# A change to a kernel

A Trainium2 kernel in raw Bass for eight cores. Each change is traced through the code before it is run; then its result is given, and at the end why.

## The kernel

This version passes the check below. Parts that the changes do not touch are left out, as marked.

~~~python
from contextlib import ExitStack
import concourse.bass as bass
from concourse import mybir
F32 = mybir.dt.float32
F32R = mybir.dt.float32r
I32 = mybir.dt.int32
U32 = mybir.dt.uint32
ALU = mybir.AluOpType
ACT = mybir.ActivationFunctionType
AX = mybir.AxisListType.X
B, NUM_NUM, NUM_CAT, VOCAB = 2048, 13, 26, 1250
E, L, H = 64, 3, 2
F = NUM_NUM + NUM_CAT
D = E // H
SCALE = float(D) ** -0.5
P = 128
CORES = 8
PER_CORE = B // CORES
J = 3
T = 2
G = 2
TOK = J * F
QROWS = T * F
GROUP = T * J
GROUPS = -(-PER_CORE // GROUP)
CHUNKS = -(-GROUPS // G)
PAIRS = CHUNKS // 2
COLS = CHUNKS * G * T
MAIN = 17
SAMPLES = G * J
MAIN_ROWS = MAIN * SAMPLES
REST_ROWS = (NUM_CAT - MAIN) * SAMPLES
REST_ODD = P // 2
REST_ALL = REST_ODD + REST_ROWS
CAT_COLS = MAIN_ROWS + REST_ROWS
NUM_ROWS = NUM_NUM * SAMPLES
MAIN_IDX, REST_IDX = CHUNKS * T, PAIRS * T
PARTS = -(-GROUPS * J // P)
ROWS = -(-GROUPS * J // PARTS)
AHEAD, PAST = 3, 4
STEPS = range(-AHEAD, CHUNKS + PAST)
def groups_in(c):
    return min(G, GROUPS - c * G)
def recsys_attention(nc, num, cat, tables, w_key, w_val, wres_t, w_fin, b_fin, out):
    with ExitStack() as ctx:
        def sb(name, shape, dt=F32):
            return ctx.enter_context(nc.sbuf_tensor(name, shape, dt))
        def bank(name):
            return ctx.enter_context(nc.psum_tensor(name, [P, 512], F32))
        def sem(name):
            return ctx.enter_context(nc.semaphore(name))
        def each_layer(name, layers=L):
            return [sem(f"{name}{n}") for n in range(layers)]
# ... lines 54 to 67 left out
        res_parts = [sb(f"res_{part}", [P, L - 1, T, E], F32R) for part in ("hi", "lo")]
        out_parts = [sb(f"out_{part}", [P, H, T, F], F32R) for part in ("hi", "lo")]
        fin_b = sb("fin_b", [ROWS, 1])
        ident = sb("ident", [P, P])
        same = sb("same", [P, J])
        halves = sb("halves", [P, T])
        idx = MAIN_IDX + REST_IDX
        cat_sb = sb("cat_sb", [P, idx + 2], I32)
        cat_all = sb("cat_all", [P, idx + 2])
        cat_f, main_base, rest_base = cat_all[:, 0:idx], cat_all[:, idx:idx + 1], cat_all[:, idx + 1:]
        neg_f = sb("neg_f", [P, idx])
        row_main = sb("row_main", [P, CHUNKS, T], U32)
        row_rest = sb("row_rest", [P, PAIRS, T], U32)
        num_in = sb("num_in", [NUM_ROWS, CHUNKS * T + 2 * E])
        num_sb, num_w, num_b = num_in[:, 0:CHUNKS * T], num_in[:, CHUNKS * T:CHUNKS * T + E], num_in[:, CHUNKS * T + E:]
        tok_main = sb("tok_main", [MAIN_ROWS, CHUNKS, T, E])
        tok_rest = sb("tok_rest", [REST_ALL, PAIRS, T, E])
        tok_num = sb("tok_num", [NUM_ROWS, 2, T, E])
        tok_mul = sb("tok_mul", [NUM_ROWS, T, E])
        x_hi = [sb(f"x_hi{n}", [P, G, TOK], F32R) for n in range(L)]
        x_lo = [sb(f"x_lo{n}", [P, G, TOK], F32R) for n in range(L)]
        x_diag = [sb(f"x_diag{n}", [P, G, J, T, F]) for n in range(L)]
        x_end = sb("x_end", [P, G, J, F])
        keys = [sb(f"keys{n}", [P, G, J, H, F]) for n in range(L)]
        vals = [sb(f"vals{n}", [TOK, G, T, H, E]) for n in range(L - 1)]
        probs = [sb(f"probs{n}", [QROWS, G, H, J, F]) for n in range(L)]
        top = [sb(f"top{n}", [QROWS, G, J, H]) for n in range(L)]
        den = [sb(f"den{n}", [QROWS, G, H, J]) for n in range(L)]
        inv = [sb(f"inv{n}", [QROWS, G, H, J]) for n in range(L)]
        mix = [sb(f"mix{n}", [TOK, G * H, J, T, F]) for n in range(L - 1)]
        worth = sb("worth", [QROWS, H, G, J, F])
        gain = sb("gain", [QROWS, H, G, J, F])
        skip = sb("skip", [P, G, J, F])
        num_h = sb("num_h", [QROWS, H, G, J])
        part_h = sb("part_h", [QROWS, H, G, J])
        partial = sb("partial", [QROWS, CHUNKS * G, J])
        partial_skip = sb("partial_skip", [P, CHUNKS * G, J])
        z, size, ez, y = [sb(name, [ROWS, PARTS * T]) for name in ("z", "size", "ez", "y")]
        ps_key, ps_s, ps_t = bank("ps_key"), bank("ps_s"), bank("ps_t")
        ps_val, ps_worth = bank("ps_val"), bank("ps_worth")
        ps_y = [bank(f"ps_y{n}") for n in range(L - 1)]
        ps_x = bank("ps_x")
        kq_loaded = sem("kq_loaded")
        vo_loaded = sem("vo_loaded")
        res_loaded = sem("res_loaded")
        num_loaded = sem("num_loaded")
        fin_loaded = sem("fin_loaded")
        cat_loaded = sem("cat_loaded")
        res_zeroed = sem("res_zeroed")
        blank = sem("blank")
        masks_made = sem("masks_made")
        key_prod = sem("key_prod")
        val_prod = sem("val_prod")
        out_prod = sem("out_prod")
# ... lines 122 to 126 left out
        parts_made = sem("parts_made")
        idx_step = sem("idx_step")
        mul_done = sem("mul_done")
        num_ready = sem("num_ready")
        main_in = [sem(f"main_in{k}") for k in range(4)]
        rest_in = [sem(f"rest_in{k}") for k in range(2)]
        x_turned = sem("x_turned")
# ... lines 134 to 158 left out
        y_step = sem("y_step")
        written = sem("written")
        tab_rows = tables.rearrange("c v e -> (c v) e")
        mix_t = ps_t[0:TOK, :].rearrange("p (n q) -> p n q", q=P)
        last_l = L - 1
        KEYS_MADE, VALS_MADE, RES_MADE, OUT_MADE = 1, 2, 3, 4
        def chunks_at(i):
            return [i - lag if 0 <= i - lag < CHUNKS else None for lag in range(-AHEAD, PAST + 1)]
        def even(ng):
            return ng * TOK + ng * TOK % 2
        with nc.Block() as block:
            @block.sync
            def _(sp):
                sp.dma_start(cat_sb[:], cat).then_inc(cat_loaded, 16)
                sp.dma_start(val_in[:], w_val).then_inc(vo_loaded, 16)
                sp.dma_start(fin_in[:], w_fin).then_inc(fin_loaded, 16)
                sp.wait_ge(res_zeroed, 1)
                for t in range(T):
                    sp.dma_start(res_w[E * t:E * (t + 1), :, t, :], wres_t.rearrange("l i o -> i l o")).then_inc(res_loaded, 16)
                sp.wait_ge(y_step, 6)
                sp.dma_start(out, y[:]).then_inc(written, 16)
                sp.wait_ge(written, 16)
            @block.gpsimd
            def _(pool):
                def gather_main(c, t):
                    if c >= 4:
                        pool.wait_ge(x_turned, c - 3)
                    pool.indirect_dma_start(
                        out=tok_main[:, c, t, :], out_offset=None, in_=tab_rows,
                        in_offset=bass.IndirectOffsetOnAxis(ap=row_main[0:MAIN_ROWS, c, t:t + 1], axis=0),
                    ).then_inc(main_in[c % 4], 16)
                def gather_rest(m, t):
                    if m >= 2:
                        pool.wait_ge(x_turned, 2 * m - 3)
                    pool.indirect_dma_start(
                        out=tok_rest[:, m, t, :], out_offset=None, in_=tab_rows,
                        in_offset=bass.IndirectOffsetOnAxis(ap=row_rest[0:REST_ALL, m, t:t + 1], axis=0),
                    ).then_inc(rest_in[m % 2], 16)
                def gather_next(i, k):
                    m, odd = (i + 3) // 2, (i + 3) % 2
                    if 1 <= m < PAIRS:
                        if odd == 0:
                            if k < 2:
                                gather_main(2 * m, k)
                            else:
                                gather_rest(m, 0)
                        elif k == 0:
                            gather_rest(m, 1)
                        else:
                            gather_main(2 * m + 1, k - 1)
                def multiply_numbers(c):
                    if c:
                        pool.wait_ge(num_ready, c)
                    nc.gpsimd.tensor_tensor(
                        tok_mul[:], num_w.unsqueeze(1).to_broadcast([NUM_ROWS, T, E]),
                        num_sb[:, c * T:(c + 1) * T].unsqueeze(2).to_broadcast([NUM_ROWS, T, E]),
                        ALU.mult).then_inc(mul_done, 1)
                def add_bias(c):
                    pool.wait_ge(mul_done, c + 1)
                    if c >= 2:
                        pool.wait_ge(x_turned, c - 1)
                    nc.gpsimd.tensor_tensor(tok_num[:, c % 2], tok_mul[:],
                                            num_b.unsqueeze(1).to_broadcast([NUM_ROWS, T, E]), ALU.add).then_inc(num_ready, 1)
                def multiply_skip(c):
                    pool.wait_ge(diag_ready[last_l], c + 1)
                    if c:
                        pool.wait_ge(skip_summed, c)
                    ng = groups_in(c)
                    nc.gpsimd.tensor_tensor(skip[:, 0:ng].rearrange("p g j f -> p (g j) f"),
                                            x_end[:, 0:ng].rearrange("p g j f -> p (g j) f"),
                                            skip_w[:].unsqueeze(1).to_broadcast([P, ng * J, F]), ALU.mult).then_inc(skip_ready, 1)
                def multiply_worth(c):
                    pool.wait_ge(val_ready[last_l], c + 1)
                    pool.wait_ge(exp_ready[last_l], c + 1)
                    if c:
                        pool.wait_ge(num_done, c)
                    ng = groups_in(c)
                    nc.gpsimd.tensor_tensor(gain[:, :, 0:ng].rearrange("p h g j k -> p h g (j k)"),
                                            probs[last_l][:, 0:ng].rearrange("p g h j k -> p h g (j k)"),
                                            worth[:, :, 0:ng].rearrange("p h g j k -> p h g (j k)"), ALU.mult).then_inc(gain_ready, 1)
                nc.gpsimd.memset(res_w[:], 0.0).then_inc(res_zeroed, 1)
                nc.gpsimd.memset(ident[:], 0.0)
                nc.gpsimd.memset(same[:], 1.0).then_inc(blank, 1)
                pool.wait_ge(blank, 1)
                nc.gpsimd.affine_select(out=ident[:], in_=ident[:], compare_op=ALU.not_equal, fill=1.0, base=0,
                                        pattern=[[-1, P]], channel_multiplier=1)
                nc.gpsimd.affine_select(out=same[:], in_=same[:], compare_op=ALU.is_ge, fill=0.0, base=0,
                                        pattern=[[-F, J]], channel_multiplier=1).then_inc(blank, 1)
                pool.wait_ge(blank, 2)
                nc.gpsimd.affine_select(out=same[:], in_=same[:], compare_op=ALU.is_ge, fill=0.0, base=F - 1,
                                        pattern=[[F, J]], channel_multiplier=-1)
                for x in x_diag:
                    last = nc.gpsimd.memset(x[:], 0.0)
                last.then_inc(masks_made, 1)
                pool.wait_ge(idx_step, 5)
                for t in range(T):
                    gather_main(0, t)
                pool.wait_ge(idx_step, 6)
                for t in range(T):
                    gather_rest(0, t)
                pool.wait_ge(num_loaded, 16)
                multiply_numbers(0)
                add_bias(0)
                for t in range(T):
                    gather_main(1, t)
                for i in STEPS:
# ... lines 265 to 272 left out
                    if this is not None:
                        pool.wait_ge(sub_ready[0], this + 1)
                    gather_next(i, 2)
                    if past2 is not None:
                        multiply_worth(past2)
                for k in range(4):
                    pool.wait_ge(main_in[k], 16 * T * len(range(k, CHUNKS, 4)))
                for k in range(2):
                    pool.wait_ge(rest_in[k], 16 * T * len(range(k, PAIRS, 2)))
            @block.tensor
            def _(pe):
                def turn(c):
                    m, rest = c // 2, slice(c % 2 * REST_ODD, c % 2 * REST_ODD + REST_ROWS)
                    pe.wait_ge(main_in[c % 4], 16 * T * (c // 4 + 1))
                    pe.wait_ge(rest_in[m % 2], 16 * T * (m // 2 + 1))
                    pe.wait_ge(num_ready, c + 1)
                    if c:
                        pe.wait_ge(diag_ready[0], c)
                    nc.tensor.transpose(ps_x[:, 0:MAIN_ROWS], tok_main[:, c].rearrange("p t e -> p (t e)"),
                                        ident[0:MAIN_ROWS, 0:MAIN_ROWS])
                    nc.tensor.transpose(ps_x[:, MAIN_ROWS:CAT_COLS], tok_rest[rest, m].rearrange("p t e -> p (t e)"),
                                        ident[rest, rest])
                    nc.tensor.transpose(ps_x[:, CAT_COLS:CAT_COLS + NUM_ROWS], tok_num[:, c % 2].rearrange("p t e -> p (t e)"),
                                        ident[0:NUM_ROWS, 0:NUM_ROWS]).then_inc(x_turned, 1)
                def by_parts(out, w_parts, x_parts, stop=True):
                    for k, (w, x) in enumerate(((0, 0), (0, 1), (1, 0))):
                        last = nc.tensor.matmul(out, w_parts[w], x_parts[x], start=(k == 0), stop=(stop and k == 2), skip_group_check=True)
                    return last
                def flat(parts, *at):
                    names = "abcd"[:len(parts[0].shape) - 1 - len(at)]
                    return [x[(slice(None), *at)].rearrange(f"p {' '.join(names)} -> p ({' '.join(names)})") for x in parts]
                def x_parts(n, ng):
                    return [x[:].rearrange("p g x -> p (g x)")[:, 0:even(ng)] for x in (x_hi[n], x_lo[n])]
                def project_keys(n, c):
                    ng = groups_in(c)
                    high, low = x_parts(n, ng)
                    pe.wait_ge(hi_ready[n], c + 1)
# ... lines 310 to 318 left out
                def project_values(n, c):
                    for g in range(groups_in(c)):
                        last = by_parts(ps_val[0:TOK, g * T * H * E:(g + 1) * T * H * E], (x_hi[n][:, g, :], x_lo[n][:, g, :]),
                                        flat(val_parts, n))
                    last.then_inc(val_done[n], 1)
                def project_worth(c):
                    ng = groups_in(c)
                    for h in range(H):
                        last = by_parts(ps_worth[0:QROWS, h * G * TOK:h * G * TOK + even(ng)], flat(out_parts, h), x_parts(last_l, ng))
                    last.then_inc(val_done[last_l], 1)
                def turn_probs(n, c):
                    for g in range(groups_in(c)):
                        for h in range(H):
                            k = (g * H + h) * P
                            last = nc.tensor.transpose(ps_t[0:TOK, k:k + QROWS], probs[n][:, g, h, :, :].rearrange("p j k -> p (j k)"),
                                                       ident[0:QROWS, 0:QROWS])
                    last.then_inc(t_done[n], 1)
                def score(n, c):
                    for g in range(groups_in(c)):
                        for j in range(J):
                            k = (g * J + j) * H * F
                            last = nc.tensor.matmul(ps_s[0:QROWS, k:k + H * F], x_diag[n][:, g, j, :, :].rearrange("p t q -> p (t q)"),
                                                    keys[n][:, g, j, :, :].rearrange("p h k -> p (h k)"),
                                                    start=True, stop=True, skip_group_check=True)
                    last.then_inc(s_done[n], 1)
                def skip_into(n, c):
                    ng = groups_in(c)
                    by_parts(ps_y[n][:, 0:even(ng)], flat(res_parts, n), x_parts(n, ng), stop=False)
                def mix_values(n, c):
                    for g in range(groups_in(c)):
                        for h in range(H):
                            for t in range(T):
                                last = nc.tensor.matmul(ps_y[n][E * t:E * (t + 1), g * TOK:(g + 1) * TOK], vals[n][:, g, t, h, :],
                                                        mix[n][:, g * H + h, :, t, :],
                                                        start=False, stop=(h == H - 1), skip_group_check=True)
                    last.then_inc(y_done[n], 1)
                def wait(s, count):
                    if count > 0:
                        pe.wait_ge(s, count)
# ... lines 358 to 365 left out
                for h, ps in enumerate((ps_val, ps_worth)):
# ... lines 367 to 370 left out
                    nc.tensor.matmul(ps[0:E, (L - 1) * E:L * E], wo_sb[rows, L - 1, :], wv_sb[rows, L - 1, 0, :],
                                     start=True, stop=True, skip_group_check=True).then_inc(val_prod, 1)
                pe.wait_ge(masks_made, 1)
                turn(0)
# ... lines 375 to 379 left out
                nc.tensor.matmul(ps_s[:, H * F:(H + 1) * F], wres_sb, fin_w,
                                 start=True, stop=True, skip_group_check=True).then_inc(out_prod, 1)
                keys_taken = values_taken = turned_taken = (None, 0)
                scores_taken = (out_kept, 1)
                for i in STEPS:
# ... lines 385 to 451 left out
                    if this is not None:
                        pe.wait_ge(val_ready[0], this + 1)
                        pe.wait_ge(mix_ready[0], this + 1)
                        mix_values(0, this)
                pe.wait_ge(fin_done, CHUNKS)
                pe.wait_ge(diag_ready[0], CHUNKS)
                for part in range(PARTS):
                    rows = slice(part * ROWS, (part + 1) * ROWS)
                    for x, ones in ((partial, same[0:QROWS, 0:T]), (partial_skip, halves[:])):
                        last = nc.tensor.matmul(ps_x[0:ROWS, part * T:(part + 1) * T], x[:].rearrange("p s j -> p (s j)")[:, rows], ones,
                                                start=(x is partial), stop=(x is partial_skip), skip_group_check=True)
                last.then_inc(z_done, 1)
            @block.scalar
            def _(act):
                def copy(to, of):
                    return nc.scalar.activation(to, of, ACT.Copy)
                def tokens(ng, rows):
                    return ps_x[rows, 0:G * TOK].rearrange("p (f g j) -> p g j f", g=G, j=J)[:, 0:ng]
                def sums(n, ng, rows):
                    return ps_y[n - 1][rows, 0:ng * TOK].rearrange("p (g j f) -> p g j f", g=ng, j=J)
                def take_high(n, ng, x):
                    copy(x_hi[n][:, 0:ng].rearrange("p g (j f) -> p g j f", j=J), x).then_inc(hi_ready[n], 1)
                def take_halves(n, ng, xs):
                    for t, x in enumerate(xs):
                        last = copy(x_diag[n][E * t:E * (t + 1), 0:ng, :, t, :], x)
                    last.then_inc(diag_ready[n], 1)
                half_rows = [slice(E * t, E * (t + 1)) for t in range(T)]
                def take_x_high(c):
                    ng = groups_in(c)
                    act.wait_ge(x_turned, c + 1)
                    take_high(0, ng, tokens(ng, slice(0, P)))
                def take_x_halves(c):
                    ng = groups_in(c)
                    act.wait_ge(lo_ready[0], c + 1)
                    take_halves(0, ng, [tokens(ng, rows) for rows in half_rows])
                def take_y_high(n, c):
                    ng = groups_in(c)
                    act.wait_ge(y_done[n], c + 1)
                    take_high(n + 1, ng, sums(n + 1, ng, slice(0, P)))
                def take_y_halves(n, c):
                    ng = groups_in(c)
                    act.wait_ge(lo_ready[n + 1], c + 1)
                    if n + 1 == last_l:
                        if c:
                            act.wait_ge(skip_ready, c)
                        copy(x_end[:, 0:ng], sums(n + 1, ng, slice(0, P)))
                    take_halves(n + 1, ng, [sums(n + 1, ng, rows) for rows in half_rows])
                def take_keys(n, c):
                    ng = groups_in(c)
                    act.wait_ge(key_done[n], c + 1)
                    copy(keys[n][:, 0:ng].rearrange("p g j h k -> p h (g j) k"),
                         ps_key[:, 0:H * G * TOK].rearrange("p (h n k) -> p h n k", h=H, k=F)[:, :, 0:ng * J]).then_inc(key_ready[n], 1)
                def take_values(n, c):
                    ng = groups_in(c)
                    act.wait_ge(val_done[n], c + 1)
                    copy(vals[n][:, 0:ng].rearrange("p g t h e -> p (g t h e)"), ps_val[0:TOK, 0:ng * T * H * E]).then_inc(val_ready[n], 1)
                def take_worth(c):
                    ng = groups_in(c)
                    act.wait_ge(val_done[last_l], c + 1)
                    if c:
                        act.wait_ge(gain_ready, c)
                    copy(worth[:, :, 0:ng].rearrange("p h g j k -> p h (g j k)"),
                         ps_worth[0:QROWS, 0:H * G * TOK].rearrange("p (h x) -> p h x", h=H)[:, :, 0:ng * TOK]).then_inc(val_ready[last_l], 1)
                def spread(n, c, js=range(J)):
                    k = groups_in(c) * H
                    act.wait_ge(t_done[n], c + 1)
                    for j in js:
                        last = nc.scalar.activation(mix[n][:, 0:k, j, :, :].rearrange("p n t q -> p n (t q)"), mix_t[:, 0:k, 0:QROWS],
                                                    ACT.Copy, scale=same[0:TOK, j:j + 1])
                    if j == J - 1:
                        last.then_inc(mix_ready[n], 1)
                def exponentials(n, c):
                    ng = groups_in(c)
                    act.wait_ge(sub_ready[n], c + 1)
                    nc.scalar.activation(probs[n][:, 0:ng], probs[n][:, 0:ng], ACT.Exp, scale=SCALE).then_inc(exp_ready[n], 1)
                act.dma_start(key_in[:], w_key).then_inc(kq_loaded, 16)
                act.dma_start(num_in[:], num).then_inc(num_loaded, 16)
                act.dma_start(fin_b[:], b_fin).then_inc(fin_loaded, 16)
                act.wait_ge(key_kept, H)
# ... lines 531 to 581 left out
            def _(dve):
                def sums(n, c):
                    ng = groups_in(c)
                    dve.wait_ge(exp_ready[n], c + 1)
                    nc.vector.tensor_reduce(den[n][:, 0:ng], probs[n][:, 0:ng], AX, ALU.add).then_inc(den_ready[n], 1)
                def invert(n, c):
                    ng = groups_in(c)
                    dve.wait_ge(den_ready[n], c + 1)
                    nc.vector.reciprocal(inv[n][:, 0:ng], den[n][:, 0:ng]).then_inc(inv_ready[n], 1)
                def probabilities(n, c):
                    k = groups_in(c) * H * J
                    dve.wait_ge(inv_ready[n], c + 1)
                    whole = probs[n][:].rearrange("p g h j k -> p (g h j) k")[:, 0:k]
                    nc.vector.tensor_tensor(whole, whole,
                                            inv[n][:].rearrange("p g h j -> p (g h j)")[:, 0:k].unsqueeze(2).to_broadcast([QROWS, k, F]),
                                            ALU.mult).then_inc(p_ready[n], 1)
                def maxima(n, c):
                    dve.wait_ge(s_done[n], c + 1)
                    for g in range(groups_in(c)):
                        nc.vector.tensor_reduce(top[n][:, g].rearrange("p j h -> p (j h)"),
                                                ps_s[0:QROWS, g * J * H * F:(g + 1) * J * H * F].rearrange("p (r k) -> p r k", k=F),
                                                AX, ALU.max).then_inc(top_ready[n], 1)
                def subtract(n, c):
                    for g in range(groups_in(c)):
                        dve.wait_ge(top_ready[n], c * G + (g + 1))
                        last = nc.vector.tensor_tensor(
                            probs[n][:, g].rearrange("p h j k -> p j h k"),
                            ps_s[0:QROWS, g * J * H * F:(g + 1) * J * H * F].rearrange("p (j h k) -> p j h k", j=J, h=H),
                            top[n][:, g].unsqueeze(3).to_broadcast([QROWS, J, H, F]), ALU.subtract)
                    last.then_inc(sub_ready[n], 1)
                def low_part(n, c):
                    ng = groups_in(c)
                    dve.wait_ge(hi_ready[n], c + 1)
                    if n:
                        whole = ps_y[n - 1][:, 0:ng * TOK].rearrange("p (g j f) -> p g j f", g=ng, j=J)
                    else:
                        whole = ps_x[:, 0:G * TOK].rearrange("p (f g j) -> p g j f", g=G, j=J)[:, 0:ng]
                    nc.vector.tensor_tensor(x_lo[n][:, 0:ng].rearrange("p g (j f) -> p g j f", j=J), whole,
                                            x_hi[n][:, 0:ng].rearrange("p g (j f) -> p g j f", j=J), ALU.subtract).then_inc(lo_ready[n], 1)
                def skip_logits(c):
                    ng = groups_in(c)
                    dve.wait_ge(skip_ready, c + 1)
                    nc.vector.tensor_reduce(partial_skip[:, c * G:c * G + ng, :].rearrange("p g j -> p (g j)"),
                                            skip[:, 0:ng].rearrange("p g j f -> p (g j) f"), AX, ALU.add).then_inc(skip_summed, 1)
                def head_logits(c):
                    ng = groups_in(c)
                    dve.wait_ge(gain_ready, c + 1)
                    nc.vector.tensor_reduce(num_h[:, :, 0:ng], gain[:, :, 0:ng], AX, ALU.add).then_inc(num_done, 1)
                def head_means(c):
                    ng = groups_in(c)
                    dve.wait_ge(inv_ready[last_l], c + 1)
                    dve.wait_ge(num_done, c + 1)
                    nc.vector.tensor_tensor(part_h[:, :, 0:ng], num_h[:, :, 0:ng], inv[last_l][:, 0:ng].rearrange("p g h j -> p h g j"),
                                            ALU.mult).then_inc(part_done, 1)
                def add_heads(c):
                    ng = groups_in(c)
                    dve.wait_ge(part_done, c + 1)
                    nc.vector.tensor_tensor(partial[:, c * G:c * G + ng, :], part_h[:, 0, 0:ng], part_h[:, 1, 0:ng],
                                            ALU.add).then_inc(fin_done, 1)
                for x in (key_w, val_w, out_w, halves):
                    nc.vector.memset(x[:], 0.0)
                dve.wait_ge(cat_loaded, 16)
                nc.vector.tensor_copy(cat_all[:], cat_sb[:]).then_inc(idx_step, 1)
                dve.wait_ge(idx_step, 1)
                nc.vector.tensor_scalar(neg_f[:], cat_f, 0.0, float(VOCAB), ALU.is_lt, ALU.mult).then_inc(idx_step, 1)
                dve.wait_ge(idx_step, 2)
                nc.vector.tensor_tensor(neg_f[:], cat_f, neg_f[:], ALU.add).then_inc(idx_step, 1)
                dve.wait_ge(idx_step, 3)
                nc.vector.tensor_scalar(cat_f, neg_f[:], 0.0, float(VOCAB - 1), ALU.max, ALU.min).then_inc(idx_step, 1)
                dve.wait_ge(idx_step, 4)
                nc.vector.tensor_scalar(row_main[:].rearrange("p c t -> p (c t)"), cat_f[:, 0:MAIN_IDX], main_base, None,
                                        ALU.add).then_inc(idx_step, 1)
                nc.vector.tensor_scalar(row_rest[:].rearrange("p m t -> p (m t)"), cat_f[:, MAIN_IDX:], rest_base, None,
                                        ALU.add).then_inc(idx_step, 1)
                for x in (partial, partial_skip):
                    nc.vector.memset(x[:, GROUPS:, :], 0.0)
                for t in range(T):
                    nc.vector.memset(halves[E * t:E * (t + 1), t:t + 1], 1.0)
                for h, ps in enumerate((ps_key, ps_t)):
                    dve.wait_ge(key_prod, h + 1)
                    for t in range(T):
                        half = slice(E * t, E * (t + 1))
                        last = nc.vector.tensor_copy(key_w[half, :, h, t, :], ps[half, 0:L * E].rearrange("p (n x) -> p n x", n=L))
                    last.then_inc(key_kept, 1)
                for h, ps in enumerate((ps_val, ps_worth)):
                    dve.wait_ge(val_prod, h + 1)
                    for t in range(T):
                        half = slice(E * t, E * (t + 1))
                        last = nc.vector.tensor_copy(val_w[half, :, t, h, :], ps[half, 0:(L - 1) * E].rearrange("p (n x) -> p n x", n=L - 1))
                    last.then_inc(val_kept, 1)
                for h, ps in enumerate((ps_val, ps_worth)):
                    last = nc.vector.tensor_copy(mixed_w[:, h, :, :], ps[0:E, (L - 1) * E:L * E].unsqueeze(1).to_broadcast([E, T, E]))
                last.then_inc(mixed_kept, 1)
                def low_weights(k, whole, parts):
                    dve.wait_ge(hi_made, k)
                    nc.vector.tensor_tensor(parts[1][:], whole[:], parts[0][:], ALU.subtract).then_inc(parts_made, 1)
                low_weights(KEYS_MADE, key_w, key_parts)
                low_part(0, 0)
                low_weights(VALS_MADE, val_w, val_parts)
                dve.wait_ge(out_prod, 1)
                for t in range(T):
                    half = slice(E * t, E * (t + 1))
# ... lines 684 to 687 left out
                for i in STEPS:
# ... lines 689 to 722 left out
                    if ahead1:
                        low_part(0, ahead1)
                dve.wait_ge(fin_loaded, 16 * 2)
                dve.wait_ge(z_done, 1)
                nc.vector.tensor_scalar(z[:], ps_x[0:ROWS, 0:PARTS * T], fin_b[:, 0:1], None, ALU.add).then_inc(y_step, 1)
                dve.wait_ge(y_step, 1)
                nc.vector.scalar_tensor_tensor(out=size[:], in0=z[:], scalar=-1.0, in1=z[:], op0=ALU.mult, op1=ALU.max).then_inc(y_step, 1)
                dve.wait_ge(e_done, 1)
                nc.vector.tensor_scalar(y[:], ez[:], 1.0, None, ALU.add).then_inc(y_step, 1)
                nc.vector.scalar_tensor_tensor(out=z[:], in0=z[:], scalar=0.0, in1=ez[:], op0=ALU.is_ge,
                                               op1=ALU.max).then_inc(y_step, 1)
                dve.wait_ge(y_step, 3)
                nc.vector.reciprocal(size[:], y[:]).then_inc(y_step, 1)
                dve.wait_ge(y_step, 5)
                nc.vector.tensor_tensor(y[:], z[:], size[:], ALU.mult).then_inc(y_step, 1)
def kernel(**inputs):
    import numpy as np
    import concourse.bacc as bacc
    from concourse.bass_utils import run_bass_kernel_spmd as run
    a = {k.removeprefix("L0_rec_"): np.asarray(v) for k, v in inputs.items()}
    order = np.minimum(np.arange(COLS * J), PER_CORE - 1)
    def by_category(x):
        rows = x[order].reshape(CHUNKS, G, T, J, NUM_CAT).transpose(4, 1, 3, 0, 2).reshape(CAT_COLS, CHUNKS, T)
        main, rest = np.zeros((P, CHUNKS, T), np.int32), np.zeros((P, PAIRS, T), np.int32)
        main[:MAIN_ROWS] = rows[:MAIN_ROWS]
        rest[:REST_ROWS] = rows[MAIN_ROWS:, 0::2]
        rest[REST_ODD:REST_ALL] = rows[MAIN_ROWS:, 1::2]
        return np.concatenate([main.reshape(P, -1), rest.reshape(P, -1)], axis=1)
    def by_number(x):
        return np.ascontiguousarray(x[order].reshape(CHUNKS, G, T, J, NUM_NUM).transpose(4, 1, 3, 0, 2).reshape(NUM_ROWS, CHUNKS * T))
    fin = a["W_final"].reshape(F, E)
    shared = {
        "tables": a["cat_tables"],
        "w_key": np.stack([a["W_K"]] * T + [a["W_Q"]]).transpose(2, 1, 0, 3),
        "w_val": np.stack([a["W_V"]] * T + [a["W_O"].transpose(0, 2, 1)]).transpose(2, 1, 0, 3),
        "wres_t": a["W_Res"][:L - 1].transpose(0, 2, 1),
        "w_fin": np.concatenate([fin[NUM_NUM:].T, fin[:NUM_NUM].T] + [a["W_Res"][L - 1]] * T, axis=1),
        "b_fin": np.repeat(a["b_final"][None], ROWS, axis=0),
    }
    shared = {k: np.ascontiguousarray(v) for k, v in shared.items()}
    first_row = np.repeat(np.arange(NUM_CAT, dtype=np.int32) * VOCAB, SAMPLES)
    base = np.zeros((P, 2), np.int32)
    base[:MAIN_ROWS, 0] = first_row[:MAIN_ROWS]
    base[:REST_ROWS, 1] = base[REST_ODD:REST_ALL, 1] = first_row[MAIN_ROWS:]
    num_weights = np.concatenate([np.repeat(a[name], SAMPLES, axis=0) for name in ("W_num", "b_num")], axis=1)
    cores = []
    for c in range(CORES):
        mine = slice(c * PER_CORE, (c + 1) * PER_CORE)
        cores.append({"num": np.concatenate([by_number(a["r_num_features"][mine]), num_weights], axis=1),
                      "cat": np.concatenate([by_category(a["r_cat_features"][mine]), base], axis=1)} | shared)
    nc = bacc.Bacc("TRN2", target_bir_lowering=False, num_devices=CORES)
    args = [nc.dram_tensor(f"in_{name}", x.shape, mybir.dt.from_np(x.dtype), kind="ExternalInput").ap() for name, x in cores[0].items()]
    args.append(nc.dram_tensor("out_y", (ROWS, PARTS * T), F32, kind="ExternalOutput").ap())
    recsys_attention(nc, *args)
    r = run(nc, [{f"in_{k}": v for k, v in x.items()} for x in cores], core_ids=list(range(CORES)))
    def in_order(y):
        rows = np.asarray(y).reshape(ROWS, PARTS, T).transpose(1, 0, 2).reshape(-1, T)[:GROUPS * J]
        return rows.reshape(GROUPS, J, T).transpose(0, 2, 1).reshape(-1)[:PER_CORE]
    return np.ascontiguousarray(np.concatenate([in_order(x["out_y"]) for x in r.results]))
~~~

## The check

Each version is built for the chip and then run in the instruction-level simulator with its race detector on. The run must end, and the outputs must be finite and agree with the reference within bounds. A version can fail by a data race, a semaphore race, a deadlock, NaN or inf, wrong values, a read of memory that it has not written, or a refusal by the build. The simulator fills memory that was never written with NaN and refuses most reads of bytes that still belong to an earlier tile.

## Change 1, to the kernel above

~~~diff
--- before.py
+++ after.py
@@ -24,17 +24,17 @@
 GROUP = T * J
 GROUPS = -(-PER_CORE // GROUP)
 CHUNKS = -(-GROUPS // G)
-PAIRS = CHUNKS // 2
-COLS = CHUNKS * G * T
+NT = G * T
+COLS = CHUNKS * NT
+CAT_ROWS = J * NUM_CAT
+NUM_ROWS = J * NUM_NUM
 MAIN = 17
-SAMPLES = G * J
-MAIN_ROWS = MAIN * SAMPLES
-REST_ROWS = (NUM_CAT - MAIN) * SAMPLES
+MAIN_GROUP = MAIN * J
+REST_GROUP = CAT_ROWS - MAIN_GROUP
+MAIN_ROWS, REST_ROWS = G * MAIN_GROUP, G * REST_GROUP
 REST_ODD = P // 2
 REST_ALL = REST_ODD + REST_ROWS
-CAT_COLS = MAIN_ROWS + REST_ROWS
-NUM_ROWS = NUM_NUM * SAMPLES
-MAIN_IDX, REST_IDX = CHUNKS * T, PAIRS * T
+PAIRS = CHUNKS // 2
 PARTS = -(-GROUPS * J // P)
 ROWS = -(-GROUPS * J // PARTS)
 AHEAD, PAST = 3, 4
@@ -71,19 +71,17 @@
         ident = sb("ident", [P, P])
         same = sb("same", [P, J])
         halves = sb("halves", [P, T])
-        idx = MAIN_IDX + REST_IDX
-        cat_sb = sb("cat_sb", [P, idx + 2], I32)
-        cat_all = sb("cat_all", [P, idx + 2])
-        cat_f, main_base, rest_base = cat_all[:, 0:idx], cat_all[:, idx:idx + 1], cat_all[:, idx + 1:]
-        neg_f = sb("neg_f", [P, idx])
+        main_sb, rest_sb = [sb(name, [P, COLS + 1], I32) for name in ("main_sb", "rest_sb")]
+        main_f, rest_f = [sb(name, [P, COLS + 1]) for name in ("main_f", "rest_f")]
+        neg_f = sb("neg_f", [P, COLS])
         row_main = sb("row_main", [P, CHUNKS, T], U32)
         row_rest = sb("row_rest", [P, PAIRS, T], U32)
-        num_in = sb("num_in", [NUM_ROWS, CHUNKS * T + 2 * E])
+        num_in = sb("num_in", [G * NUM_ROWS, CHUNKS * T + 2 * E])
         num_sb, num_w, num_b = num_in[:, 0:CHUNKS * T], num_in[:, CHUNKS * T:CHUNKS * T + E], num_in[:, CHUNKS * T + E:]
         tok_main = sb("tok_main", [MAIN_ROWS, CHUNKS, T, E])
         tok_rest = sb("tok_rest", [REST_ALL, PAIRS, T, E])
-        tok_num = sb("tok_num", [NUM_ROWS, 2, T, E])
-        tok_mul = sb("tok_mul", [NUM_ROWS, T, E])
+        tok_num = sb("tok_num", [G * NUM_ROWS, 2, T, E])
+        tok_mul = sb("tok_mul", [G * NUM_ROWS, T, E])
         x_hi = [sb(f"x_hi{n}", [P, G, TOK], F32R) for n in range(L)]
         x_lo = [sb(f"x_lo{n}", [P, G, TOK], F32R) for n in range(L)]
         x_diag = [sb(f"x_diag{n}", [P, G, J, T, F]) for n in range(L)]
@@ -112,7 +110,9 @@
         res_loaded = sem("res_loaded")
         num_loaded = sem("num_loaded")
         fin_loaded = sem("fin_loaded")
-        cat_loaded = sem("cat_loaded")
+        main_loaded = sem("main_loaded")
+        rest_loaded = sem("rest_loaded")
+        rest_blank = sem("rest_blank")
         res_zeroed = sem("res_zeroed")
         blank = sem("blank")
         masks_made = sem("masks_made")
@@ -162,6 +162,7 @@
         mix_t = ps_t[0:TOK, :].rearrange("p (n q) -> p n q", q=P)
         last_l = L - 1
         KEYS_MADE, VALS_MADE, RES_MADE, OUT_MADE = 1, 2, 3, 4
+        MAIN_IDX_MADE, REST_IDX_MADE = 5, 10
         def chunks_at(i):
             return [i - lag if 0 <= i - lag < CHUNKS else None for lag in range(-AHEAD, PAST + 1)]
         def even(ng):
@@ -169,7 +170,17 @@
         with nc.Block() as block:
             @block.sync
             def _(sp):
-                sp.dma_start(cat_sb[:], cat).then_inc(cat_loaded, 16)
+                for g in range(G):
+                    rows, skip = slice(g * MAIN_GROUP, (g + 1) * MAIN_GROUP), g * T
+                    sp.dma_start(main_sb[rows, 0:COLS - skip], cat[0:MAIN_GROUP, skip:COLS]).then_inc(main_loaded, 16)
+                    sp.dma_start(main_sb[rows, COLS:], cat[0:MAIN_GROUP, COLS:]).then_inc(main_loaded, 16)
+                sp.wait_ge(rest_blank, 1)
+                for odd in range(2):
+                    for g in range(G):
+                        first, skip = odd * REST_ODD + g * REST_GROUP, (odd * G + g) * T
+                        rows = slice(first, first + REST_GROUP)
+                        sp.dma_start(rest_sb[rows, 0:COLS - skip], cat[MAIN_GROUP:, skip:COLS]).then_inc(rest_loaded, 16)
+                        sp.dma_start(rest_sb[rows, COLS:], cat[MAIN_GROUP:, COLS:]).then_inc(rest_loaded, 16)
                 sp.dma_start(val_in[:], w_val).then_inc(vo_loaded, 16)
                 sp.dma_start(fin_in[:], w_fin).then_inc(fin_loaded, 16)
                 sp.wait_ge(res_zeroed, 1)
@@ -189,7 +200,7 @@
                     ).then_inc(main_in[c % 4], 16)
                 def gather_rest(m, t):
                     if m >= 2:
-                        pool.wait_ge(x_turned, 2 * m - 3)
+                        pool.wait_ge(x_turned, 2 * m - 2)
                     pool.indirect_dma_start(
                         out=tok_rest[:, m, t, :], out_offset=None, in_=tab_rows,
                         in_offset=bass.IndirectOffsetOnAxis(ap=row_rest[0:REST_ALL, m, t:t + 1], axis=0),
@@ -210,15 +221,15 @@
                     if c:
                         pool.wait_ge(num_ready, c)
                     nc.gpsimd.tensor_tensor(
-                        tok_mul[:], num_w.unsqueeze(1).to_broadcast([NUM_ROWS, T, E]),
-                        num_sb[:, c * T:(c + 1) * T].unsqueeze(2).to_broadcast([NUM_ROWS, T, E]),
+                        tok_mul[:], num_w.unsqueeze(1).to_broadcast([G * NUM_ROWS, T, E]),
+                        num_sb[:, c * T:(c + 1) * T].unsqueeze(2).to_broadcast([G * NUM_ROWS, T, E]),
                         ALU.mult).then_inc(mul_done, 1)
                 def add_bias(c):
                     pool.wait_ge(mul_done, c + 1)
                     if c >= 2:
                         pool.wait_ge(x_turned, c - 1)
                     nc.gpsimd.tensor_tensor(tok_num[:, c % 2], tok_mul[:],
-                                            num_b.unsqueeze(1).to_broadcast([NUM_ROWS, T, E]), ALU.add).then_inc(num_ready, 1)
+                                            num_b.unsqueeze(1).to_broadcast([G * NUM_ROWS, T, E]), ALU.add).then_inc(num_ready, 1)
                 def multiply_skip(c):
                     pool.wait_ge(diag_ready[last_l], c + 1)
                     if c:
@@ -250,10 +261,10 @@
                 for x in x_diag:
                     last = nc.gpsimd.memset(x[:], 0.0)
                 last.then_inc(masks_made, 1)
-                pool.wait_ge(idx_step, 5)
+                pool.wait_ge(idx_step, MAIN_IDX_MADE)
                 for t in range(T):
                     gather_main(0, t)
-                pool.wait_ge(idx_step, 6)
+                pool.wait_ge(idx_step, REST_IDX_MADE)
                 for t in range(T):
                     gather_rest(0, t)
                 pool.wait_ge(num_loaded, 16)
@@ -282,18 +293,21 @@
             @block.tensor
             def _(pe):
                 def turn(c):
+                    ng = groups_in(c)
                     m, rest = c // 2, slice(c % 2 * REST_ODD, c % 2 * REST_ODD + REST_ROWS)
+                    x = ps_x[:, 0:G * TOK].rearrange("p (g x) -> p g x", g=G)
                     pe.wait_ge(main_in[c % 4], 16 * T * (c // 4 + 1))
                     pe.wait_ge(rest_in[m % 2], 16 * T * (m // 2 + 1))
                     pe.wait_ge(num_ready, c + 1)
                     if c:
                         pe.wait_ge(diag_ready[0], c)
-                    nc.tensor.transpose(ps_x[:, 0:MAIN_ROWS], tok_main[:, c].rearrange("p t e -> p (t e)"),
+                    nc.tensor.transpose(x[:, :, 0:MAIN_GROUP], tok_main[:, c].rearrange("p t e -> p (t e)"),
                                         ident[0:MAIN_ROWS, 0:MAIN_ROWS])
-                    nc.tensor.transpose(ps_x[:, MAIN_ROWS:CAT_COLS], tok_rest[rest, m].rearrange("p t e -> p (t e)"),
+                    nc.tensor.transpose(x[:, :, MAIN_GROUP:CAT_ROWS], tok_rest[rest, m].rearrange("p t e -> p (t e)"),
                                         ident[rest, rest])
-                    nc.tensor.transpose(ps_x[:, CAT_COLS:CAT_COLS + NUM_ROWS], tok_num[:, c % 2].rearrange("p t e -> p (t e)"),
-                                        ident[0:NUM_ROWS, 0:NUM_ROWS]).then_inc(x_turned, 1)
+                    rows = ng * NUM_ROWS
+                    nc.tensor.transpose(x[:, 0:ng, CAT_ROWS:TOK],
+                                        tok_num[0:rows, c % 2].rearrange("p t e -> p (t e)"), ident[0:rows, 0:rows]).then_inc(x_turned, 1)
                 def by_parts(out, w_parts, x_parts, stop=True):
                     for k, (w, x) in enumerate(((0, 0), (0, 1), (1, 0))):
                         last = nc.tensor.matmul(out, w_parts[w], x_parts[x], start=(k == 0), stop=(stop and k == 2), skip_group_check=True)
@@ -466,7 +480,7 @@
                 def copy(to, of):
                     return nc.scalar.activation(to, of, ACT.Copy)
                 def tokens(ng, rows):
-                    return ps_x[rows, 0:G * TOK].rearrange("p (f g j) -> p g j f", g=G, j=J)[:, 0:ng]
+                    return ps_x[rows, 0:ng * TOK].rearrange("p (g f j) -> p g j f", g=ng, j=J)
                 def sums(n, ng, rows):
                     return ps_y[n - 1][rows, 0:ng * TOK].rearrange("p (g j f) -> p g j f", g=ng, j=J)
                 def take_high(n, ng, x):
@@ -615,7 +629,7 @@
                     if n:
                         whole = ps_y[n - 1][:, 0:ng * TOK].rearrange("p (g j f) -> p g j f", g=ng, j=J)
                     else:
-                        whole = ps_x[:, 0:G * TOK].rearrange("p (f g j) -> p g j f", g=G, j=J)[:, 0:ng]
+                        whole = ps_x[:, 0:ng * TOK].rearrange("p (g f j) -> p g j f", g=ng, j=J)
                     nc.vector.tensor_tensor(x_lo[n][:, 0:ng].rearrange("p g (j f) -> p g j f", j=J), whole,
                                             x_hi[n][:, 0:ng].rearrange("p g (j f) -> p g j f", j=J), ALU.subtract).then_inc(lo_ready[n], 1)
                 def skip_logits(c):
@@ -638,21 +652,26 @@
                     dve.wait_ge(part_done, c + 1)
                     nc.vector.tensor_tensor(partial[:, c * G:c * G + ng, :], part_h[:, 0, 0:ng], part_h[:, 1, 0:ng],
                                             ALU.add).then_inc(fin_done, 1)
+                nc.vector.memset(rest_sb[:], 0).then_inc(rest_blank, 1)
+                nc.vector.memset(main_sb[:], 0)
                 for x in (key_w, val_w, out_w, halves):
                     nc.vector.memset(x[:], 0.0)
-                dve.wait_ge(cat_loaded, 16)
-                nc.vector.tensor_copy(cat_all[:], cat_sb[:]).then_inc(idx_step, 1)
-                dve.wait_ge(idx_step, 1)
-                nc.vector.tensor_scalar(neg_f[:], cat_f, 0.0, float(VOCAB), ALU.is_lt, ALU.mult).then_inc(idx_step, 1)
-                dve.wait_ge(idx_step, 2)
-                nc.vector.tensor_tensor(neg_f[:], cat_f, neg_f[:], ALU.add).then_inc(idx_step, 1)
-                dve.wait_ge(idx_step, 3)
-                nc.vector.tensor_scalar(cat_f, neg_f[:], 0.0, float(VOCAB - 1), ALU.max, ALU.min).then_inc(idx_step, 1)
-                dve.wait_ge(idx_step, 4)
-                nc.vector.tensor_scalar(row_main[:].rearrange("p c t -> p (c t)"), cat_f[:, 0:MAIN_IDX], main_base, None,
-                                        ALU.add).then_inc(idx_step, 1)
-                nc.vector.tensor_scalar(row_rest[:].rearrange("p m t -> p (m t)"), cat_f[:, MAIN_IDX:], rest_base, None,
-                                        ALU.add).then_inc(idx_step, 1)
+                def make_rows(steps, raw, whole, rows, k):
+                    idx = whole[:, 0:COLS].rearrange("p (n x) -> p n x", x=k)[:, :, 0:T]
+                    neg = neg_f[:].rearrange("p (n x) -> p n x", x=k)[:, :, 0:T]
+                    nc.vector.tensor_copy(whole[:], raw[:]).then_inc(idx_step, 1)
+                    dve.wait_ge(idx_step, steps + 1)
+                    nc.vector.tensor_scalar(neg, idx, 0.0, float(VOCAB), ALU.is_lt, ALU.mult).then_inc(idx_step, 1)
+                    dve.wait_ge(idx_step, steps + 2)
+                    nc.vector.tensor_tensor(neg, idx, neg, ALU.add).then_inc(idx_step, 1)
+                    dve.wait_ge(idx_step, steps + 3)
+                    nc.vector.tensor_scalar(idx, neg, 0.0, float(VOCAB - 1), ALU.max, ALU.min).then_inc(idx_step, 1)
+                    dve.wait_ge(idx_step, steps + 4)
+                    nc.vector.tensor_scalar(rows[:], idx, whole[:, COLS:], None, ALU.add).then_inc(idx_step, 1)
+                dve.wait_ge(main_loaded, 16 * 2 * G)
+                make_rows(0, main_sb, main_f, row_main, G * T)
+                dve.wait_ge(rest_loaded, 16 * 2 * 2 * G)
+                make_rows(MAIN_IDX_MADE, rest_sb, rest_f, row_rest, 2 * G * T)
                 for x in (partial, partial_skip):
                     nc.vector.memset(x[:, GROUPS:, :], 0.0)
                 for t in range(T):
@@ -742,14 +761,9 @@
     a = {k.removeprefix("L0_rec_"): np.asarray(v) for k, v in inputs.items()}
     order = np.minimum(np.arange(COLS * J), PER_CORE - 1)
     def by_category(x):
-        rows = x[order].reshape(CHUNKS, G, T, J, NUM_CAT).transpose(4, 1, 3, 0, 2).reshape(CAT_COLS, CHUNKS, T)
-        main, rest = np.zeros((P, CHUNKS, T), np.int32), np.zeros((P, PAIRS, T), np.int32)
-        main[:MAIN_ROWS] = rows[:MAIN_ROWS]
-        rest[:REST_ROWS] = rows[MAIN_ROWS:, 0::2]
-        rest[REST_ODD:REST_ALL] = rows[MAIN_ROWS:, 1::2]
-        return np.concatenate([main.reshape(P, -1), rest.reshape(P, -1)], axis=1)
+        return np.ascontiguousarray(x[order].reshape(COLS, J, NUM_CAT).transpose(2, 1, 0).reshape(CAT_ROWS, COLS))
     def by_number(x):
-        return np.ascontiguousarray(x[order].reshape(CHUNKS, G, T, J, NUM_NUM).transpose(4, 1, 3, 0, 2).reshape(NUM_ROWS, CHUNKS * T))
+        return np.ascontiguousarray(x[order].reshape(CHUNKS, G, T, J, NUM_NUM).transpose(1, 4, 3, 0, 2).reshape(G * NUM_ROWS, CHUNKS * T))
     fin = a["W_final"].reshape(F, E)
     shared = {
         "tables": a["cat_tables"],
@@ -760,11 +774,9 @@
         "b_fin": np.repeat(a["b_final"][None], ROWS, axis=0),
     }
     shared = {k: np.ascontiguousarray(v) for k, v in shared.items()}
-    first_row = np.repeat(np.arange(NUM_CAT, dtype=np.int32) * VOCAB, SAMPLES)
-    base = np.zeros((P, 2), np.int32)
-    base[:MAIN_ROWS, 0] = first_row[:MAIN_ROWS]
-    base[:REST_ROWS, 1] = base[REST_ODD:REST_ALL, 1] = first_row[MAIN_ROWS:]
-    num_weights = np.concatenate([np.repeat(a[name], SAMPLES, axis=0) for name in ("W_num", "b_num")], axis=1)
+    base = np.repeat(np.arange(NUM_CAT, dtype=np.int32) * VOCAB, J)[:, None]
+    num_weights = np.concatenate([np.repeat(a[name], J, axis=0) for name in ("W_num", "b_num")], axis=1)
+    num_weights = np.concatenate([num_weights] * G)
     cores = []
     for c in range(CORES):
         mine = slice(c * PER_CORE, (c + 1) * PER_CORE)
~~~

### Trace

1. The diff, hunk by hunk.
 - Constants: row counts become per group. CAT_ROWS = 78, NUM_ROWS = 39, MAIN_GROUP = 51, REST_GROUP = 27, MAIN_ROWS = 102, REST_ROWS = 54, REST_ALL = 118, COLS = 22·4 = 88, PAIRS = 11.
 - SBUF: `cat_sb`, `cat_all` give way to `main_sb`, `rest_sb`, `main_f`, `rest_f`, each [128, 89]; `neg_f` is [128, 88]; number tiles get `G * NUM_ROWS` = 78 rows.
 - Semaphores: `cat_loaded` out; `main_loaded`, `rest_loaded`, `rest_blank` in. Constants 5 and 10 for `idx_step`.
 - SP: one index load becomes 4 main DMAs, a wait, and 8 rest DMAs.
 - Pool: `gather_rest` waits for 2m-2; number shapes and index thresholds change.
 - PE: `turn` writes group-major columns of `ps_x`.
 - ACT and DVE: `tokens` and `low_part` read `ps_x` as (g f j).
 - DVE: two new memsets, `make_rows` twice, new load waits.
 - Host: `cat` becomes [78, 89]; numbers and weights are ordered group first.

2. Constants and tiles. MAIN_ROWS = 2·51 = 102 equals the old 17·6; REST_ROWS = 54 equals 9·6; G·NUM_ROWS = 78 equals the old 13·6. The token tiles keep their sizes. Four index tiles of 356 bytes per partition replace two of about 270 bytes, a small growth, so no sum is needed.

3. SP, main part. For g = 0, rows 0:51, columns 0:88 come from `cat[0:51, 0:88]`; for g = 1, rows 51:102, columns 0:86 come from `cat[0:51, 2:88]`. Column 88 comes from the base column. The source and destination widths agree (88 and 86). All four DMAs stand at the top of the SP stream, before `sp.wait_ge(rest_blank, 1)`.
 Who else writes `main_sb`? DVE has `nc.vector.memset(main_sb[:], 0)`, covering all 128 partitions and all 89 columns, so it includes every byte that the DMAs write. What orders the memset against the DMAs? The memset carries no `then_inc`. SP waits for nothing before the four `dma_start` calls. DVE's `dve.wait_ge(main_loaded, 16 * 2 * G)` comes after the memset, so it cannot hold the memset behind the DMAs either.
 Could `rest_blank` serve? It is incremented by the memset before it, of `rest_sb`, and SP waits on it only after it has issued the main DMAs. The two writes therefore have no path between them in either direction. The Trainium skill's big-picture page says that engines are independent processors, and that unsynchronised concurrent access to the same memory is a hazard. This is a write-write race on partitions 0 to 101 of `main_sb`. If the memset landed last, the indices would be zero; in the likely timing the memset comes early, but it is still unordered.

4. SP, rest part. First DMA after `sp.wait_ge(rest_blank, 1)`, which the memset of `rest_sb` increments on completion. Rows: odd 0 uses 0:27 and 27:54; odd 1 uses 64:91 and 91:118. Skips are 0, 2, 4, 6. Eight DMAs of 16 make 128, which equals `16 * 2 * 2 * G` = 128. The main wait is 64 for four DMAs. Both waits take the whole total, so partial completions cannot meet them. The memset against the rest DMAs is ordered; it shows the edge that the main part lacks.

5. `make_rows`, main: k = 4, `idx` is [128, 22, 2] out of columns n·4 + {0, 1}. For g = 1 these hold cat columns n·4 + 2 + {0, 1}, the second group's samples. Largest column read is 85, below 86, so DMA bytes are used. Rest: k = 8, [128, 11, 2], largest column 81; with skip 6 the DMA fills 0:82. Middle trip n = 5, odd 1, g 0: column 40 holds cat column 44 = 11·4, chunk 11. Correct.
 Rows 102:128 of `main_sb` and columns 86, 87 of the second group hold memset zeros, so nothing unwritten is copied. The copy's reads of those bytes follow the memset on the same engine, with four other memsets between, though no wait covers that memset.
 `idx_step` runs 1 to 5 and then 6 to 10. The second call waits 6, 7, 8, 9. Is `neg_f` overwritten too early? Its second write follows the wait for 6, by when the main steps are past 4. That closes it. Pool's 5 and 10 match the row writes.

6. `gather_rest`: does 2m-2 deadlock? `gather_rest(m, 0)` runs at i = 2m-3 in `gather_next(i, 2)`, after `pool.wait_ge(sub_ready[0], this + 1)` with this = 2m-3. That subtraction needs chunk 2m-3 turned, so `x_turned` is already 2m-2. `gather_rest(m, 1)` comes a step later. For m = 2, i = 1: value 2 needed, chunk 1 turned. For m = 10, i = 17: value 18, chunk 17 turned. No cycle here.

7. `turn`. `x` is [128, 2, 117] over columns 0:234 of one bank. The outputs are 2·51 = 102, 2·27 = 54 and ng·39 columns, matching the input rows. The elements are fp32, so the pairwise rule for 1- and 2-byte transposes does not apply. For c = 21, ng = 1: rows = 39, and columns 78:117 of the first group are filled; readers take 0:117. Is a 3-D output on a transpose accepted? Matmuls here already take a 3-D moving operand against a flat output, but the Trainium skill does not say what the builder checks on a transpose output. No printed line refuses it.

8. Readers. "p (g f j) -> p g j f" with ng = 2 splits 234 as 2·39·3: row g·117 + f·3 + j. Main rows are g·51 + cat·3 + j, rest continue at 51, numbers at 78 with num·3 + j. The host's `transpose(1, 4, 3, 0, 2)` gives (g, num, j), and `num_weights` is repeated J and then stacked G times. Values agree.

9. Host `cat`: [78, 88] joined with an int32 base of [78, 1]. The old code stored into int32 arrays, while the new one keeps the input's type; the input type is not printed, so nothing is concluded.

10. Weighing. The `main_sb` race stands on every schedule as a missing edge: four SP DMAs and one DVE memset write the same bytes, with neither a wait before the DMAs nor an increment on the memset. It falls at the start of the run, before any output. The transpose shape and the input type are only possible build refusals. The forecast is that the race detector reports the unordered writes to `main_sb`.

Verdict before the run: it fails with a data race (chance of passing: 4 in 100).

### Result

The version was refused by the build.

~~~text
ValueError: Your last dimension for in_cat ap.ap=[[89, 51]] isn't contiguous! This results in O(n) DMAs for 1 element each. Fix or silence with `dma_start(..., allow_slow_non_contiguous=True)` or `with nc.allow_non_contiguous_dma(reason=...)`, which add [1, 1] padding
  line 788, in kernel: recsys_attention(nc, *args)
  line 171, in recsys_attention: @block.sync
  line 176, in _: sp.dma_start(main_sb[rows, COLS:], cat[0:MAIN_GROUP, COLS:]).then_inc(main_loaded, 16)
~~~

## Trying a fix

The message names the source `in_cat` of `cat[0:MAIN_GROUP, COLS:]`. The change appended a one-column base, so this slice has 51 rows, step 89 and a run of one int. With the unit dimension gone, the last step is 89. The rest load `cat[MAIN_GROUP:, COLS:]` repeats the slip over 27 rows. A repair can bring the base in by a contiguous run. Source windows start at `skip` 0, 2, 4 or 6, and destination column 88 must hold the base, so columns 88, 90, 92 and 94 must hold it; filling all of 88 to 94 takes seven copies. One load per group then replaces two, halving both load counts. Step 3's missing edge also stands: the `main_sb` memset needs an increment, and SP must wait before its first load.

~~~diff
--- before.py
+++ after.py
@@ -171,15 +171,13 @@
             @block.sync
             def _(sp):
+                sp.wait_ge(rest_blank, 2)
                 for g in range(G):
                     rows, skip = slice(g * MAIN_GROUP, (g + 1) * MAIN_GROUP), g * T
-                    sp.dma_start(main_sb[rows, 0:COLS - skip], cat[0:MAIN_GROUP, skip:COLS]).then_inc(main_loaded, 16)
-                    sp.dma_start(main_sb[rows, COLS:], cat[0:MAIN_GROUP, COLS:]).then_inc(main_loaded, 16)
-                sp.wait_ge(rest_blank, 1)
+                    sp.dma_start(main_sb[rows, :], cat[0:MAIN_GROUP, skip:skip + COLS + 1]).then_inc(main_loaded, 16)
                 for odd in range(2):
                     for g in range(G):
                         first, skip = odd * REST_ODD + g * REST_GROUP, (odd * G + g) * T
                         rows = slice(first, first + REST_GROUP)
-                        sp.dma_start(rest_sb[rows, 0:COLS - skip], cat[MAIN_GROUP:, skip:COLS]).then_inc(rest_loaded, 16)
-                        sp.dma_start(rest_sb[rows, COLS:], cat[MAIN_GROUP:, COLS:]).then_inc(rest_loaded, 16)
+                        sp.dma_start(rest_sb[rows, :], cat[MAIN_GROUP:, skip:skip + COLS + 1]).then_inc(rest_loaded, 16)
                 sp.dma_start(val_in[:], w_val).then_inc(vo_loaded, 16)
                 sp.dma_start(fin_in[:], w_fin).then_inc(fin_loaded, 16)
@@ -654,5 +652,5 @@
                                             ALU.add).then_inc(fin_done, 1)
                 nc.vector.memset(rest_sb[:], 0).then_inc(rest_blank, 1)
-                nc.vector.memset(main_sb[:], 0)
+                nc.vector.memset(main_sb[:], 0).then_inc(rest_blank, 1)
                 for x in (key_w, val_w, out_w, halves):
                     nc.vector.memset(x[:], 0.0)
@@ -669,7 +667,7 @@
                     dve.wait_ge(idx_step, steps + 4)
                     nc.vector.tensor_scalar(rows[:], idx, whole[:, COLS:], None, ALU.add).then_inc(idx_step, 1)
-                dve.wait_ge(main_loaded, 16 * 2 * G)
+                dve.wait_ge(main_loaded, 16 * G)
                 make_rows(0, main_sb, main_f, row_main, G * T)
-                dve.wait_ge(rest_loaded, 16 * 2 * 2 * G)
+                dve.wait_ge(rest_loaded, 16 * 2 * G)
                 make_rows(MAIN_IDX_MADE, rest_sb, rest_f, row_rest, 2 * G * T)
                 for x in (partial, partial_skip):
@@ -775,5 +773,5 @@
     }
     shared = {k: np.ascontiguousarray(v) for k, v in shared.items()}
-    base = np.repeat(np.arange(NUM_CAT, dtype=np.int32) * VOCAB, J)[:, None]
+    base = np.repeat(np.arange(NUM_CAT, dtype=np.int32) * VOCAB, J)[:, None].repeat((2 * G - 1) * T + 1, axis=1)
     num_weights = np.concatenate([np.repeat(a[name], J, axis=0) for name in ("W_num", "b_num")], axis=1)
     num_weights = np.concatenate([num_weights] * G)
~~~

Every index load now has 89 contiguous ints per row. Its furthest source end is 6 + 89 = 95, the width of `cat`. Base copies that land before column 88 start at 86 for main and 82 for rest, past the last columns read, 85 and 81. Two main loads give 32 and four rest loads give 64. Both memsets precede all loads. The remaining risk is a build refusal of the 3-D transpose outputs, so a pass is likely but not sure. Chance of passing: 81 in 100.

The patched version failed with a data race.

~~~text
PsumBankConflict: PSUM bank conflict (core 0): PE WRITE(ps_x) and the earlier PE WRITE(ps_x) both use PSUM bank 7, partitions 0-31, and nothing orders them: the earlier instruction is PE instruction #1718 and engine PE is only synchronized with PE instructions through #1681. PSUM collision: two Tensor Engine matmuls from different row tiles (stationary operands at SBUF partitions 64 and 0, tiling mode 64x128) write the same PSUM bank quadrant (partitions 0-127 and 0-127) without ordering. The PE array runs different row tiles of one tiling mode concurrently; on trn2 this is NRT error 1004 (PSUM_COLLISION) at 4 or more fp32 columns per matmul and silently wrong sums at 1-2 columns. Order the two with a semaphore wait, or put them on different banks. (neuron-cc's scheduler fences such pairs, in a pass concourse does not run; Tile serializes the accesses to each PSUM bank.)
[cut]
~~~

### A second try, on top of the first

The first faults are gone: the build accepts the loads and transposes, and another fault shows. Two PE writes of `ps_x`, bank 7, come from row tiles at partitions 64 and 0 in mode 64x128 with no wait between. At c = 21, `turn` transposes `tok_rest` rows 64 to 117, 54 rows, then `tok_num[0:rows]`. There `groups_in(21)` = 43 - 42 = 1, so `rows = ng * NUM_ROWS` is 39. Both fit a 64-row tile, and queue order does not separate different row tiles. Elsewhere 78 number rows need the full array. So the change's `rows` set this off; 1718 and 1681 cannot be placed from the printed lines, and the message's end is cut. Repair: transpose all `G * NUM_ROWS` rows always, as the original did. The host fills both groups, and with 78 rows, which need the full array, no wait is needed.

~~~diff
--- before.py
+++ after.py
@@ -292,5 +292,4 @@
             def _(pe):
                 def turn(c):
-                    ng = groups_in(c)
                     m, rest = c // 2, slice(c % 2 * REST_ODD, c % 2 * REST_ODD + REST_ROWS)
                     x = ps_x[:, 0:G * TOK].rearrange("p (g x) -> p g x", g=G)
@@ -304,7 +303,6 @@
                     nc.tensor.transpose(x[:, :, MAIN_GROUP:CAT_ROWS], tok_rest[rest, m].rearrange("p t e -> p (t e)"),
                                         ident[rest, rest])
-                    rows = ng * NUM_ROWS
-                    nc.tensor.transpose(x[:, 0:ng, CAT_ROWS:TOK],
-                                        tok_num[0:rows, c % 2].rearrange("p t e -> p (t e)"), ident[0:rows, 0:rows]).then_inc(x_turned, 1)
+                    nc.tensor.transpose(x[:, :, CAT_ROWS:TOK], tok_num[:, c % 2].rearrange("p t e -> p (t e)"),
+                                        ident[0:G * NUM_ROWS, 0:G * NUM_ROWS]).then_inc(x_turned, 1)
                 def by_parts(out, w_parts, x_parts, stop=True):
                     for k, (w, x) in enumerate(((0, 0), (0, 1), (1, 0))):
~~~

With 78 rows, the last chunk's number transpose takes the same full-array form as in every other chunk, so it is no second 64-row tile. Its output is 2 times 39 = 78 columns. The extra 39 fall in the second group, which no reader takes at c = 21, and `order` is clipped so their sources are real numbers. No count changes. What remains is a fault still hidden behind this stop, such as wrong values, though the layouts agree. Chance of passing: 90 in 100.

The patched version passed the check.

The pass confirms the cure: contiguous runs bring the base in, the loads of `main_sb` follow its memset, and the last chunk's number transpose uses the full array again; the patched version was not run on a chip. It gives up the 39-row transpose and adds six base columns to `cat`. The main loads now wait for both memsets, though only that of `main_sb` concerns them. The waits were not tested alone.

## Why change 1 failed

The deciding rule is the builder's: in raw Bass, a DMA whose last dimension is not contiguous is refused unless explicitly allowed. The Trainium skill's DMA page gives the cost behind it: such a transfer lowers to one descriptor per element. Before the change, both base columns lay inside the rows that `sp.dma_start(cat_sb[:], cat)` loads whole.

The refusal hid a second fault. The skill's PSUM page says that different row tiles may not access one bank at the same time, and that software must keep them apart. Before the change `turn` always passed 78 number rows, more than a half-array tile holds, so the odd chunks' rest transpose never had a second half-array tile behind it in `turn`.

The unordered memset of `main_sb` is a fault by the printed lines. No run reported it, since the first patch mended it together with the loads.

On a chip. The build refuses this version, so no program exists and nothing reaches a chip.

The trace in hindsight. Step 3 closed the base load with "Column 88 comes from the base column" and checked the widths of the other DMAs, without writing out the pattern of a one-column DRAM slice. Step 4 passed over the same slice for the rest rows. The missing edge that step 3 found stands by the lines, but step 10 forecast it as the outcome, although a build refusal comes before any simulated race.

Step 7 worked out that the last chunk has 39 number rows, then checked only which columns are filled and read. It did not ask which row tile 39 rows take, next to a rest transpose that starts at partition 64. The forecast of the first try missed this as well, naming only a build refusal as the remaining risk.

Step 7's question about a 3-D transpose output and step 9's about the input type are settled by the pass: the patched version still has 3-D transpose outputs and still keeps the input's type, and it builds and runs.

To carry over. When a change replaces a whole-row load with DMAs of column slices, write out each DRAM pattern with its size-one dimensions dropped and check that the last step is 1, or that the DMA explicitly allows another. Do this before looking for races, since a build refusal is met first. When a change shrinks the rows of a transpose or matmul, even in the last chunk alone, work out its row tile again and compare it with its neighbours in the same PSUM bank.
